# A change to a kernel

A Trainium2 kernel in raw Bass. Each change is traced through the code before it is run; then its result is given, and at the end why.

## The inputs

From the reference program:

~~~python
kernel_name = 'mk_audio_tower_d1_tok_audfeat768_r4_592173'
~~~

The reference program's inputs, by name, type and shape:

~~~text
x: float32 [8, 750, 192]
L0_tok_gamma: float32 [192]
L0_tok_beta: float32 [192]
L0_tok_w: float32 [192]
L0_tok_b: float32 [1]
L0_attn_qkv_w: float32 [576, 192]
L0_attn_qkv_b: float32 [576]
L0_attn_out_w: float32 [192, 192]
L0_attn_out_b: float32 [192]
L0_attn_rel_pos_emb: float32 [33, 16]
L0_ffn_w1: float32 [512, 192, 16]
L0_ffn_w2: float32 [192, 512, 16]
~~~

## The kernel

This version passes the check below. Parts that the changes do not touch are left out, as marked.

~~~python
import concourse.bass as bass
from concourse import mybir
from contextlib import ExitStack
F32 = mybir.dt.float32
F16 = mybir.dt.float16
BF16 = mybir.dt.bfloat16
I32 = mybir.dt.int32
U32 = mybir.dt.uint32
ALU = mybir.AluOpType
ACT = mybir.ActivationFunctionType
AX = mybir.AxisListType
B, N, D = 8, 750, 192
# ... lines 13 to 27 left out
TOK = B * T
UT = 3
UN = 128 * UT
UNITS = -(-TOK // UN)
TOKP = UNITS * UN
KT1 = D * CP // 128
MC = HID // 128
# ... lines 35 to 47 left out
def select_and_prepare(nc, sb, pb, sem, x, gamma, beta, w, bias, w1, w2, scores_dram, sorted_dram,
# ... lines 49 to 116 left out
    TURNS = list(turns())
# ... lines 118 to 127 left out
    first_turn = [next(i for i, t in enumerate(TURNS) if t[0] == p) for p in range(MC + 2)]
    last_turn = [max(i for i, t in enumerate(TURNS) if t[0] == p) for p in range(MC + 2)]
    with nc.Block() as block:
# ... lines 131 to 208 left out
        def _(pe):
            pe.wait_ge(ident_ready, 1)
            for i, (piece, f) in enumerate(TURNS):
                if i == first_turn[piece]:
# ... lines 213 to 330 left out
def attention(nc, sb, pb, sem, qkv_w, qkv_b, out_w, out_b, rel, sorted_dram, parts_dram, skew_dram, h2_dram,
# ... lines 332 to 433 left out
    E_JOBS = [("A", 0), ("A", 1), ("A", 2)] + [("O", i) for i in range(3)]
# ... lines 435 to 585 left out
    def norm_no(b, which):
        if which == 0:
            return 2 * b + 1
        return 2 * B + 1 if isinstance(b, int) and b == B - 1 else 2 * b + 4
# ... lines 590 to 668 left out
    def split_values(dve, chain, b, half, k):
        v = V[:, :, half * HALF:(half + 1) * HALF].rearrange("p j (h d) -> p j h d", d=HD)
        vs = [VS[:, :, half * NH2:(half + 1) * NH2, q * HD:(q + 1) * HD] for q in range(3)]
        if k == 0:
            if not (isinstance(b, int) and b == 0):
# ... lines 674 to 716 left out
    def load_band(sp, b, h):
# ... lines 718 to 720 left out
        if not (isinstance(b, int) and b * STEPS + (h - 1) * NT <= 0):
# ... lines 722 to 728 left out
    def load_tokens(sp, b):
        rows = sorted_dram[bass.ds(b * N, T), :] if not isinstance(b, int) else sorted_dram[b * N:b * N + T, :]
# ... lines 731 to 744 left out
    def store_results(sp, b):
        sp.wait_ge(xn_ready, norm_no(b, 1))
        for t, dram in ((h2, h2_dram), (xn, x2_dram)):
            first = (b + 1) * T
            rows = dram[bass.ds(first, T), :] if not isinstance(b, int) else dram[first:first + T, :]
# ... lines 750 to 774 left out
    with nc.Block() as block:
# ... lines 776 to 877 left out
        def _(act):
# ... lines 879 to 895 left out
            def turn(b, more):
# ... lines 897 to 913 left out
                if not more:
                    for k in range(3):
                        read_job(act, "A", k, jobs_before(b) + 6 + k, b)
# ... lines 917 to 919 left out
        def _(pe):
# ... lines 921 to 929 left out
            def turn(b, more):
                for n in range(STEPS + 2):
                    if n < STEPS:
                        pe_score(pe, b, n)
                    for kind, k, base, of in jobs_of(b, more):
                        if JOB_STEP[kind, k] == n:
                            if (kind, k) == ("A", 0):
# ... lines 937 to 1026 left out
def spline_layers(nc, sb, pb, sem, h2_dram, x2_dram, w2_dram, p2_dram, W1S, w1_unscale, ident, out):
    FN = 4 * UN
    ROUND4 = 1.5 * 2.0 ** 25
    A, BB = "A", "B"
    CH = [A, BB, 0, 1, 2, 3]
# ... lines 1032 to 1056 left out
    y_ready, t_ready, c_ready, d_ready, a_ready = [sem(n) for n in ("y3", "t3", "c3", "d3", "a3")]
    q_ready, sq_ready, q2_ready, p3_ready, q3_ready = [sem(n) for n in ("q3_", "sq3", "q23", "p33", "q33")]
    b_ready, hi_ready, lo_ready = [sem(n) for n in ("b3", "hi3", "lo3")]
    masked, basis_ready, group_used = sem("masked"), sem("basis_ready"), sem("group_used")
    l1_done, hid_ready, l2_done, low_ready, sum_ready, scaled, out_ready = [
        sem(n) for n in ("l1_done", "hid_ready", "l2_done", "low_ready", "sum_ready", "scaled3", "out_ready")]
    x_in, xb_ready, xt_done, xt_ready, h_in, stored = [
        sem(n) for n in ("x3_in", "xb_ready", "xt_done", "xt_ready", "h3_in", "stored")]
    half_ready, par_ready = sem("half_ready"), sem("par_ready")
    w2_in, p2_in, const3, stood = sem("w2_in"), sem("p2_in3"), sem("const3"), sem("stood3")
    def no(u, ch):
        if ch == A:
            return 0 if isinstance(u, int) and u == 0 else 6 * u - 4
        if ch == BB:
            return 1 if isinstance(u, int) and u == 0 else 6 * u - 3
        if isinstance(u, int) and u == UNITS:
            return 6 * u - 4 + ch
        return 6 * u - 2 + ch
    def group0(u, ch):
        if ch == A:
            return 0 if isinstance(u, int) and u == 0 else 22 * u - 16
        if ch == BB:
            return 4 if isinstance(u, int) and u == 0 else 22 * u - 12
        if isinstance(u, int) and u == UNITS:
            return 22 * u - 16 + 4 * ch
        return 22 * u - 10 + 4 * ch
    def groups(ch):
        return 2 if ch == BB else 4
    def slot(ch):
        return {A: 0, BB: 1}[ch] if isinstance(ch, str) else ch % 2
    def settle(eng):
        eng.sem_inc(stood, 1)
    def pe_x(pe, u, part):
        k = 2 * u + part
        if part == 0:
            pe.wait_ge(x_in, 16 * (u + 1))
        else:
            pe.wait_ge(xb_ready, u + 1)
        if not (isinstance(u, int) and k == 0):
            pe.wait_ge(xt_ready, k)
        for i in range(UT):
            src = x2l[:, i, 0:128] if part == 0 else xb[:, i, :, :].rearrange("p d a -> p (d a)")
            last = nc.tensor.transpose(PX[:, i * 128:(i + 1) * 128], src, ident[:, :])
        last.then_inc(xt_done, 1)
    def pe_l1(pe, u, ch):
        if ch == A and not (isinstance(u, int) and u == 0):
            pe.wait_ge(hid_ready, MC * u)
        e = slot(ch)
        for g in range(groups(ch)):
            pe.wait_ge(basis_ready, group0(u, ch) + g + 1)
            for r in range(4):
                k = 4 * g + r
                kt = k if ch == A else CP + k
                for m in range(MC):
                    o = L1[m][:, 0:UN]
                    last_k = ch == BB and k == 7
                    nc.tensor.matmul(o, W1S[:, kt, m, 0, :], E[:, e, 0, k, :], start=(kt == 0), stop=False)
                    nc.tensor.matmul(o, W1S[:, kt, m, 0, :], E[:, e, 1, k, :], start=False, stop=False)
                    last = nc.tensor.matmul(o, W1S[:, kt, m, 1, :], E[:, e, 0, k, :], start=False, stop=last_k)
            last.then_inc(group_used, 1)
        if ch == BB:
            pe.wait_ge(group_used, group0(u, ch) + groups(ch))
            pe.sem_inc(l1_done, 1)
    def pe_l2(pe, u, m):
        if m == 0 and not (isinstance(u, int) and u == 1):
            pe.wait_ge(sum_ready, u - 1)
        for g in range(4):
            pe.wait_ge(basis_ready, group0(u, m) + g + 1)
            for r in range(4):
                k = 4 * g + r
                for i in range(UT):
                    o = 512 * i
                    t = slice(128 * i, 128 * (i + 1))
                    w = W2S[:, m * CP + k, :, :].rearrange("p a n -> p (a n)")
                    last_k = m == MC - 1 and k == CP - 1
                    nc.tensor.matmul(L2[:, o:o + 2 * D], E[:, m % 2, 0, k, t], w, start=(m == 0 and k == 0),
                                     stop=False)
                    last = nc.tensor.matmul(L2[:, o + D:o + 2 * D], E[:, m % 2, 1, k, t], W2S[:, m * CP + k, 0, :],
                                            start=False, stop=last_k)
            last.then_inc(group_used, 1)
# ... lines 1137 to 1144 stand in the diff
        else:
# ... lines 1146 to 1151 stand in the diff
        dve.wait_ge(c_ready, n + 1)
        nc.vector.tensor_tensor(TT[:, :, :], TT[:, :, :], C16[:, slot(ch), :, :], ALU.subtract).then_inc(d_ready, 1)
    def front_2(dve, u, ch):
# ... lines 1155 to 1164 stand in the diff
    def mask(dve, u, ch, g):
        s = slot(ch)
        to = gB[:, g:g + 1] if ch == BB else 4.0 * g
        nc.vector.tensor_scalar(E[:, s, 1, 4 * g:4 * g + 4, :], C16[:, s, :, :], to, None, ALU.is_equal).then_inc(masked, 1)
    def buffer_free(dve, u, ch, g):
        if isinstance(u, int) and u == 0:
            return
        if isinstance(u, int) and u == 1 and isinstance(ch, str):
            before = (0, ch)
        else:
            before = {A: (u - 1, 2), BB: (u - 1, 3), 0: (u, A), 1: (u, BB), 2: (u, 0), 3: (u, 1)}[ch]
            if isinstance(u, int) and u == UNITS and ch in (0, 1):
                before = (u - 1, ch + 2)
        dve.wait_ge(group_used, group0(*before) + (g + 1 if g < groups(before[1]) else 0))
    def expand(dve, u, ch, g):
        s = slot(ch)
        if g == 0:
            dve.wait_ge(lo_ready, no(u, ch) + 1)
            buffer_free(dve, u, ch, 0)
            mask(dve, u, ch, 0)
        dve.wait_ge(masked, group0(u, ch) + g + 1)
        ks = slice(4 * g, 4 * g + 4)
        nc.vector.tensor_tensor(E[:, s, 0, ks, :], E[:, s, 1, ks, :], SH[:, s, :, :], ALU.mult)\
          .then_inc(half_ready, 1)
        if g + 1 < groups(ch):
            buffer_free(dve, u, ch, g + 1)
            mask(dve, u, ch, g + 1)
        dve.wait_ge(half_ready, group0(u, ch) + g + 1)
        nc.vector.tensor_tensor(E[:, s, 1, ks, :], E[:, s, 1, ks, :], SL[:, s, :, :], ALU.mult)\
          .then_inc(basis_ready, 1)
    def hidden(dve, u):
        dve.wait_ge(l1_done, u + 1)
        for m in range(MC):
            nc.vector.tensor_scalar(hid[:, m, :], L1[m][:, 0:UN], w1_unscale[:, m:m + 1], None, ALU.mult)\
              .then_inc(hid_ready, 1)
    def sums(dve, u):
        dve.wait_ge(low_ready, u + 1)
        nc.vector.tensor_tensor(low[:, :, :], l2v[:, :, 0:D], low[:, :, :], ALU.add).then_inc(sum_ready, 1)
    def dve_round(dve, front, back):
        if front:
            front_1(dve, *front)
        if back:
            expand(dve, *back, 0)
        if front:
            front_2(dve, *front)
        if back:
# ... lines 1211 to 1225 stand in the diff
        nc.scalar.activation(P2[:, :, :], TT[:, :, :], ACT.Square, bias=two[:, :], scale=-1.0).then_inc(sq_ready, 1)
        act.wait_ge(q_ready, n + 1)
# ... lines 1228 to 1233 stand in the diff
        act.wait_ge(xt_done, 2 * u + part + 1)
        if not (isinstance(u, int) and u == 0):
            act.wait_ge(y_ready, no(u - 1, A if part == 0 else BB) + 1 if not isinstance(u, int) or u > 1
                        else part + 1)
        nc.scalar.activation(xt[:, part, :], PX[:, 0:UN], ACT.Copy).then_inc(xt_ready, 1)
    def act_low(act, u):
        act.wait_ge(l2_done, u + 1)
        if not (isinstance(u, int) and u == 0):
            act.wait_ge(stored, 16 * 3 * u)
        nc.scalar.activation(low[:, :, :], l2v[:, :, D:2 * D], ACT.Copy).then_inc(low_ready, 1)
    def pool_chunk(pool, u, ch):
        n = no(u, ch)
        pool.wait_ge(q2_ready, n + 1)
        settle(pool)
        nc.gpsimd.tensor_tensor(Q2[:, :, :], Q2[:, :, :], QQ[:, :, :], ALU.mult).then_inc(q3_ready, 1)
        pool.wait_ge(hi_ready, n + 1)
        settle(pool)
        nc.gpsimd.tensor_tensor(SL[:, slot(ch), :, :], Q2[:, :, :], SH[:, slot(ch), :, :], ALU.subtract)\
          .then_inc(lo_ready, 1)
    def pool_x(pool, u):
        pool.wait_ge(x_in, 16 * (u + 1))
        if not (isinstance(u, int) and u == 0):
            pool.wait_ge(xt_done, 2 * u)
        settle(pool)
        nc.gpsimd.tensor_copy(xb[:, :, :, :], x2l[:, :, 128:D].unsqueeze(3).broadcast_to([128, UT, 64, 2]))\
          .then_inc(xb_ready, 1)
    def pool_out(pool, u):
        pool.wait_ge(sum_ready, u + 1)
        settle(pool)
        nc.gpsimd.tensor_tensor(low[:, :, :], low[:, :, :], p2row[:, :].unsqueeze(1).broadcast_to([128, UT, D]),
                                ALU.mult).then_inc(scaled, 1)
        pool.wait_ge(scaled, u + 1)
        pool.wait_ge(h_in, 16 * (u + 1))
        settle(pool)
        nc.gpsimd.tensor_tensor(low[:, :, :], low[:, :, :], h2l[:, :, :], ALU.add).then_inc(out_ready, 1)
    def rows_of(dram, u):
        rows = dram[bass.ds(u * UN, UN), :] if not isinstance(u, int) else dram[u * UN:(u + 1) * UN, :]
        return rows.rearrange("(i p) d -> p i d", p=128)
    def sp_x(sp, u):
        if not (isinstance(u, int) and u == 0):
            sp.wait_ge(xb_ready, u)
            settle(sp)
            sp.wait_ge(xt_done, 2 * u)
        sp.dma_start(x2l[:, :, :], rows_of(x2_dram, u)).then_inc(x_in, 16)
    def sp_h(sp, u):
        if not (isinstance(u, int) and u == 0):
            sp.wait_ge(out_ready, u)
        sp.dma_start(h2l[:, :, :], rows_of(h2_dram, u)).then_inc(h_in, 16)
    out_rows = out.rearrange("b t d -> (b t) d")
    def sp_out(sp, u):
        sp.wait_ge(out_ready, u + 1)
        for i in range(UT):
            n = min(128, TOK - (u * UN + 128 * i)) if isinstance(u, int) else 128
            lo = u * UN + 128 * i
            dst = out_rows[bass.ds(lo, n), :] if not isinstance(u, int) else out_rows[lo:lo + n, :]
            sp.dma_start(dst, low[0:n, i, :]).then_inc(stored, 16)
    def loop_units(eng, turn):
        turn(1)
        with eng.Fori(2, UNITS - 1) as u:
            turn(u)
        turn(UNITS - 1)
    def last_turn(u):
        return isinstance(u, int) and u == UNITS - 1
    def first_turn(u):
        return isinstance(u, int) and u == 1
    with nc.Block() as block:
        @block.sync
        def _(sp):
            sp.dma_start(p2row[:, :], p2_dram.partition_broadcast(128)).then_inc(p2_in, 16)
            sp_x(sp, 0)
            sp_h(sp, 0)
            sp.dma_start(W2S[:, :, :, :], w2_dram).then_inc(w2_in, 16)
            sp_x(sp, 1)
            def turn(u):
                if not last_turn(u):
                    sp_x(sp, u + 1)
                if not first_turn(u):
                    sp_out(sp, u - 2)
                    sp_h(sp, u - 1)
            loop_units(sp, turn)
            sp_out(sp, UNITS - 2)
            sp_h(sp, UNITS - 1)
            sp_out(sp, UNITS - 1)
            sp.wait_ge(stored, 16 * 3 * UNITS)
        @block.gpsimd
        def _(pool):
            for r in range(4):
                nc.gpsimd.memset(rbias[:, r:r + 1], 7.5 - r).then_inc(const3, 1)
            nc.gpsimd.memset(two[:, :], 2.0).then_inc(const3, 1)
            nc.gpsimd.iota(gB[:, :], pattern=[[4, 2]], base=0, channel_multiplier=8,
                           allow_small_or_imprecise_dtypes=True).then_inc(const3, 1)
            pool.wait_ge(p2_in, 16)
            pool_x(pool, 0)
            pool_chunk(pool, 0, A)
            pool_x(pool, 1)
            pool_chunk(pool, 0, BB)
            def turn(u):
                for ch in CH:
                    pool_chunk(pool, u, ch)
                    if ch == 0 and not first_turn(u):
                        pool_out(pool, u - 2)
                    if ch == 0 and not last_turn(u):
                        pool_x(pool, u + 1)
            loop_units(pool, turn)
            for m in range(MC):
                pool_chunk(pool, UNITS, m)
                if m == 1:
                    pool_out(pool, UNITS - 2)
            pool_out(pool, UNITS - 1)
        @block.scalar
        def _(act):
# ... lines 1345 to 1350 stand in the diff
            act_x(act, 1, 1)
            def turn(u):
                for ch in CH:
                    act_chunk(act, u, ch)
                    if ch == 0 and not first_turn(u):
                        act_low(act, u - 2)
                    if ch == 1 and not last_turn(u):
                        act_x(act, u + 1, 0)
                    if ch == 3 and not last_turn(u):
                        act_x(act, u + 1, 1)
            loop_units(act, turn)
            for m in range(MC):
                act_chunk(act, UNITS, m)
                if m == 1:
                    act_low(act, UNITS - 2)
            act_low(act, UNITS - 1)
        @block.tensor
        def _(pe):
            pe_x(pe, 0, 0)
            pe_x(pe, 0, 1)
            pe_l1(pe, 0, A)
            pe_x(pe, 1, 0)
            pe_x(pe, 1, 1)
            pe_l1(pe, 0, BB)
            pe.wait_ge(w2_in, 16)
            def turn(u):
                pe_l1(pe, u, A)
                pe_l1(pe, u, BB)
                if not last_turn(u):
                    pe_x(pe, u + 1, 0)
                pe_l2(pe, u, 0)
                if not last_turn(u):
                    pe_x(pe, u + 1, 1)
                for m in range(1, MC):
                    pe_l2(pe, u, m)
            loop_units(pe, turn)
            for m in range(MC):
                pe_l2(pe, UNITS, m)
        @block.vector
        def _(dve):
            dve.wait_ge(const3, 6)
            nc.vector.tensor_scalar(par[:, :], gB[:, :], 1.0, None, ALU.mult).then_inc(par_ready, 1)
            dve.wait_ge(par_ready, 1)
            nc.vector.tensor_scalar(par[:, :], par[:, :], 15, None, ALU.bitwise_and).then_inc(par_ready, 1)
# ... lines 1395 to 1410 stand in the diff
                for m in range(1, MC):
                    dve_round(dve, (u, m), (u, m - 1))
                hidden(dve, u)
            loop_units(dve, turn)
            dve_round(dve, (UNITS, 0), (UNITS - 1, 3))
            dve_round(dve, (UNITS, 1), (UNITS, 0))
            sums(dve, UNITS - 2)
            dve_round(dve, (UNITS, 2), (UNITS, 1))
            dve_round(dve, (UNITS, 3), (UNITS, 2))
            dve_round(dve, None, (UNITS, 3))
            sums(dve, UNITS - 1)
def program(nc, x, gamma, beta, w, bias, qkv_w, qkv_b, out_w, out_b, rel, w1, w2, out):
    scores_dram = nc.dram_tensor("scores_dram", (B, N), F32).ap()
    sorted_dram = nc.dram_tensor("sorted_dram", (B * N, D), F32).ap()
    w2_dram = nc.dram_tensor("w2_dram", (128, MC * CP, 2, D), F16).ap()
    parts_dram = nc.dram_tensor("parts_dram", (3, 3, 2, HALF, T), BF16).ap()
    skew_dram = nc.dram_tensor("skew_dram", (2, 128, NT, SKEW), F32).ap()
    h2_dram = nc.dram_tensor("h2_dram", (T + TOKP, D), F32).ap()
    x2_dram = nc.dram_tensor("x2_dram", (T + TOKP, D), F32).ap()
    p2_dram = nc.dram_tensor("p2_dram", (D,), F32).ap()
    with ExitStack() as whole:
        def keep(name, shape, dt):
            return whole.enter_context(nc.sbuf_tensor(name, shape, dt))
        ident = keep("ident", [128, 128], F32)
        W1S = keep("W1S", [128, KT1, MC, 2, 128], F16)
        w1_unscale = keep("w1_unscale", [128, MC], F32)
        with ExitStack() as ctx:
            sb = lambda name, shape, dt: ctx.enter_context(nc.sbuf_tensor(name, shape, dt))
            pb = lambda name, shape, dt: ctx.enter_context(nc.psum_tensor(name, shape, dt))
            sem = lambda name: ctx.enter_context(nc.semaphore(name))
            W2S = sb("W2S", [128, MC * CP, 2, D], F16)
            select_and_prepare(nc, sb, pb, sem, x, gamma, beta, w, bias, w1, w2, scores_dram, sorted_dram,
                               p2_dram, ident, W1S, W2S, w1_unscale, w2_dram)
        with ExitStack() as ctx:
            sb = lambda name, shape, dt: ctx.enter_context(nc.sbuf_tensor(name, shape, dt))
            pb = lambda name, shape, dt: ctx.enter_context(nc.psum_tensor(name, shape, dt))
            sem = lambda name: ctx.enter_context(nc.semaphore(name))
            attention(nc, sb, pb, sem, qkv_w, qkv_b, out_w, out_b, rel, sorted_dram, parts_dram, skew_dram,
                      h2_dram, x2_dram, ident)
        with ExitStack() as ctx:
            sb = lambda name, shape, dt: ctx.enter_context(nc.sbuf_tensor(name, shape, dt))
            pb = lambda name, shape, dt: ctx.enter_context(nc.psum_tensor(name, shape, dt))
            sem = lambda name: ctx.enter_context(nc.semaphore(name))
            spline_layers(nc, sb, pb, sem, h2_dram[T:, :], x2_dram[T:, :], w2_dram, p2_dram, W1S, w1_unscale, ident, out)
_INS = ['x', 'L0_tok_gamma', 'L0_tok_beta', 'L0_tok_w', 'L0_tok_b', 'L0_attn_qkv_w', 'L0_attn_qkv_b',
        'L0_attn_out_w', 'L0_attn_out_b', 'L0_attn_rel_pos_emb', 'L0_ffn_w1', 'L0_ffn_w2']
_OUTS = [((B, T, D), 'float32')]
def kernel(**inputs):
    import numpy as _np
    import concourse.bacc as _bacc
    from concourse import mybir as _mybir
    from concourse.bass_utils import run_bass_kernel_spmd as _run
    nc = _bacc.Bacc("TRN2", target_bir_lowering=False, num_devices=1)
    arrays, args = {}, []
    for name in _INS:
        a = _np.ascontiguousarray(inputs[name])
        arrays[f"in_{name}_dram"] = a
        args.append(nc.dram_tensor(f"in_{name}_dram", a.shape, _mybir.dt.from_np(a.dtype), kind="ExternalInput").ap())
    for i, (shape, dtype) in enumerate(_OUTS):
        dt = _mybir.dt.from_np(_np.dtype(dtype))
        args.append(nc.dram_tensor(f"out_{i}_dram", shape, dt, kind="ExternalOutput").ap())
    program(nc, *args)
    r = _run(nc, [arrays], core_ids=[0])
    got = tuple(r.results[0][f"out_{i}_dram"] for i in range(len(_OUTS)))
    return got[0]
~~~

## The check

Each version is built for the chip and then run in the instruction-level simulator with its race detector on. The run must end, and the outputs must be finite and agree with the reference within bounds. A version can fail by a data race, a semaphore race, a deadlock, NaN or inf, wrong values, a read of memory that it has not written, or a refusal by the build. The simulator fills memory that was never written with NaN and refuses most reads of bytes that still belong to an earlier tile.

## Change 1, to the kernel above

~~~diff
--- before.py
+++ after.py
@@ -1137,8 +1137,17 @@
         if m == MC - 1:
             pe.wait_ge(group_used, group0(u, m) + 4)
             pe.sem_inc(l2_done, 1)
-    def front_1(dve, u, ch):
-        n = no(u, ch)
+    def after(u, ch):
+        if ch == A:
+            return u, BB
+        if ch == BB:
+            return (1, A) if isinstance(u, int) and u == 0 else (u, 0)
+        if ch < MC - 1:
+            return u, ch + 1
+        if isinstance(u, int) and u >= UNITS - 1:
+            return (UNITS, 0) if u == UNITS - 1 else None
+        return u + 1, A
+    def clamp(dve, u, ch):
         if isinstance(ch, str):
             dve.wait_ge(xt_ready, 2 * u + (1 if ch == A else 2))
             src = xt[:, 0 if ch == A else 1, :]
@@ -1146,6 +1155,8 @@
             dve.wait_ge(hid_ready, MC * (u - 1) + ch + 1)
             src = hid[:, ch, :]
         nc.vector.tensor_scalar(Y[:, :], src, 8.0, -8.0, ALU.min, ALU.max).then_inc(y_ready, 1)
+    def front_1(dve, u, ch):
+        n = no(u, ch)
         dve.wait_ge(t_ready, n + 1)
         nc.vector.tensor_scalar(C16[:, slot(ch), :, :], TT[:, :, :], ROUND4, -ROUND4, ALU.add, ALU.add)\
           .then_inc(c_ready, 1)
@@ -1155,10 +1166,11 @@
         dve.wait_ge(a_ready, no(u, ch) + 1)
         nc.vector.tensor_scalar(QQ[:, :, :], TT[:, :, :], 1.0, -1.0, ALU.min, ALU.add).then_inc(q_ready, 1)
     def front_3(dve, u, ch):
-        n = no(u, ch)
-        dve.wait_ge(sq_ready, n + 1)
+        dve.wait_ge(sq_ready, no(u, ch) + 1)
         nc.vector.scalar_tensor_tensor(P2[:, :, :], TT[:, :, :], 2.0, P2[:, :, :], ALU.subtract, ALU.mult)\
           .then_inc(p3_ready, 1)
+    def front_4(dve, u, ch):
+        n = no(u, ch)
         dve.wait_ge(p3_ready, n + 1)
         dve.wait_ge(q3_ready, n + 1)
         nc.vector.tensor_tensor(Q2[:, :, :], Q2[:, :, :], P2[:, :, :], ALU.subtract).then_inc(b_ready, 1)
@@ -1211,15 +1223,24 @@
             expand(dve, *back, 1)
         if front:
             front_3(dve, *front)
-        if back:
-            for g in range(2, groups(back[1])):
-                expand(dve, *back, g)
-    def act_chunk(act, u, ch):
+            if after(*front):
+                clamp(dve, *after(*front))
+        if back and groups(back[1]) == 4:
+            expand(dve, *back, 2)
+        if front:
+            front_4(dve, *front)
+        if back and groups(back[1]) == 4:
+            expand(dve, *back, 3)
+    def act_shift(act, u, ch):
         n = no(u, ch)
         act.wait_ge(y_ready, n + 1)
+        if not (isinstance(u, int) and n == 0):
+            act.wait_ge(p3_ready, n)
         for r in range(4):
             ins = nc.scalar.activation(TT[:, r, :], Y[:, :], ACT.Identity, bias=rbias[:, r:r + 1], scale=INV_H)
         ins.then_inc(t_ready, 1)
+    def act_chunk(act, u, ch):
+        n = no(u, ch)
         act.wait_ge(d_ready, n + 1)
         nc.scalar.activation(TT[:, :, :], TT[:, :, :], ACT.Abs).then_inc(a_ready, 1)
         act.wait_ge(a_ready, n + 1)
@@ -1228,6 +1249,8 @@
         if not (isinstance(u, int) and n == 0):
             act.wait_ge(lo_ready, n)
         nc.scalar.activation(Q2[:, :, :], QQ[:, :, :], ACT.Square, scale=2.0).then_inc(q2_ready, 1)
+        if after(u, ch):
+            act_shift(act, *after(u, ch))
         act.wait_ge(b_ready, n + 1)
         nc.scalar.activation(SH[:, slot(ch), :, :], Q2[:, :, :], ACT.Copy).then_inc(hi_ready, 1)
     def act_x(act, u, part):
@@ -1345,6 +1368,7 @@
             act.wait_ge(const3, 6)
             act_x(act, 0, 0)
             act_x(act, 0, 1)
+            act_shift(act, 0, A)
             act_chunk(act, 0, A)
             act_chunk(act, 0, BB)
             act_x(act, 1, 0)
@@ -1395,16 +1419,16 @@
             dve.wait_ge(par_ready, 2)
             nc.vector.tensor_copy(gB[:, :], par[:, :]).then_inc(par_ready, 1)
             dve.wait_ge(par_ready, 3)
+            clamp(dve, 0, A)
             dve_round(dve, (0, A), None)
             dve_round(dve, (0, BB), (0, A))
             def turn(u):
                 if first_turn(u):
                     dve_round(dve, (u, A), (0, BB))
+                    hidden(dve, 0)
                 else:
                     dve_round(dve, (u, A), (u - 1, 3))
                 dve_round(dve, (u, BB), (u, A))
-                if first_turn(u):
-                    hidden(dve, 0)
                 dve_round(dve, (u, 0), (u, BB))
                 if not first_turn(u):
                     sums(dve, u - 2)
~~~

### Trace

1. The diff, hunk by hunk.
- `after(u, ch)` is new and names the chunk that follows. `clamp` takes over the xt/hid read, the Y write and the `y_ready` increment from `front_1`.
- `front_1` now starts at `wait_ge(t_ready, n + 1)` and touches TT and C16.
- `front_3` keeps `sq_ready` and the P2 write. `front_4` takes the waits on `p3_ready` and `q3_ready` and the Q2 write with `b_ready`.
- `dve_round` puts the next chunk's clamp after `front_3`, and `front_4` between `expand` 2 and 3.
- `act_shift` holds the four TT activations, with a new wait on `p3_ready`. `act_chunk` issues the next chunk's shift after `q2_ready`.
- The ACT prologue adds `act_shift(act, 0, A)`. The DVE prologue adds `clamp(dve, 0, A)`. `hidden(dve, 0)` moves to before round `(1, BB)`.

2. Is Y overwritten while ACT still reads it? Round n waits `t_ready` n+1 in `front_1`, and that increment rides on the fourth activation that reads Y. The next clamp follows on the same DVE queue. ACT is strict FIFO according to the Trainium skill's ScalarE/VectorE queue statement, and the increment fires on the last of the four. The Y overwrite is closed.

3. Is TT overwritten early? `act_shift` for number n waits `p3_ready` n, whose increment number n belongs to chunk n-1. That instruction, `scalar_tensor_tensor`, is the last reader of TT in chunk n-1. The QQ read of TT was met by ACT's wait on `q_ready`. The Square's read of TT finished before `sq_ready`, for which `front_3` waited. For n = 1, the wait is `p3_ready` 1, from chunk 0. Closed.

4. P2, QQ and Q2.
- P2 is rewritten by Square of chunk n+1. ACT reaches it after `b_ready` n+1, which the P2 reader in `front_4` raises. Closed.
- QQ is rewritten in `front_2` of the next round, after the wait on `q3_ready` n+1 in `front_4`, which is Pool's read of QQ. ACT's read of QQ for Q2 is covered too, since Pool waits on `q2_ready`. Closed.
- Q2 is written by ACT behind `lo_ready` n, as before.

5. Numbering of `y_ready`. Clamps run 0A, 0BB, 1A, 1BB, (1,0) and so on. `no` gives 0, 1, 2, 3, 4, so each clamp raises the count that its `act_shift` waits for. At the end, `after(UNITS-1, 3)` is `(UNITS, 0)`, with `no` = 6·UNITS-4, and (UNITS-1,3) is 6·UNITS-8+3 = 6·UNITS-5. Consecutive. `after(UNITS, 3)` is None, and both callers test it. In the loop `u` is no int, so `(u + 1, A)` is returned, which is what a middle trip needs.

6. Do the hid reads have a producer first? Clamp (1,0) sits in round (1,BB) and waits `hid_ready` 1. `hidden(dve, 0)` now comes just before that round on the same DVE queue. It needs `l1_done` 1, from `pe_l1(pe, 0, BB)`, which needs the basis of chunk 0BB. Its expansion is the back part of round (1,A), already issued. That position is consistent. For u = 2 the clamp (2,0) waits `hid_ready` MC+1, raised by `hidden(dve, 1)` at the end of turn 1. Closed.

7. Do the xt reads have a producer first in a middle trip? Clamp (u+1, A) sits in round (u, 3) and waits `xt_ready` 2(u+1)+1. The producer `act_x(act, u + 1, 0)` is issued after `act_chunk(act, u, 1)`, before chunk 2. The shift of (u+1, A) is inside `act_chunk(act, u, 3)`, later. Clamp (u+1, BB) sits in round (u+1, A). Its producer `act_x(act, u + 1, 1)` follows `act_chunk(act, u, 3)`, and the shift for it is inside `act_chunk(act, u + 1, A)`. Both orders hold.

8. Does the same hold in the prologue, which is written out by hand? ACT's order is `act_x(act, 0, 0)`, `act_x(act, 0, 1)`, `act_shift(act, 0, A)`, `act_chunk(act, 0, A)`, `act_chunk(act, 0, BB)`, `act_x(act, 1, 0)`, `act_x(act, 1, 1)`. Inside `act_chunk(act, 0, BB)`, `after(0, BB)` returns `(1, A)`. So `act_shift(act, 1, A)` is issued there, with n = no(1, A) = 6-4 = 2, and it waits `y_ready` 3.
- `y_ready` counts: clamp 0A gives 1, clamp 0BB gives 2 (in round (0,A)), and clamp (1,A) gives 3 (in round (0,BB)).
- Clamp (1,A) first runs `dve.wait_ge(xt_ready, 2 * u + (1 if ch == A else 2))` = 3.
- `xt_ready` counts: `act_x` (0,0) gives 1, (0,1) gives 2, (1,0) gives 3. The third is issued on ACT after `act_chunk(act, 0, BB)` ends.

9. Can anything else raise either count? The only increment of `xt_ready` is in `act_x`, on ACT. The only increment of `y_ready` is in `clamp`, on DVE. ACT stands at `y_ready` 3 with `xt_ready` at 2. DVE stands at `xt_ready` 3 with `y_ready` at 2. Neither wait can be met on any schedule. Before the change, DVE needed `xt_ready` 3 only in round (1,A), and chunk 0BB on ACT needed only `y_ready` 2, so the order was harmless.

10. Does something fail earlier? Chunk 0A: shift waits `y_ready` 1, with no `p3_ready` wait as n = 0. Clamp 0BB needs `xt_ready` 2, already raised. Shift 0BB needs `y_ready` 2 and `p3_ready` 1, both raised in round (0,A). `b_ready` 1 comes from `front_4`. In round (0,BB), C16 slot 1 is written while the back part masks from slot 0. DVE reaches its `front_3` normally, and `expand` 0 and 1 of chunk 0A come before the stuck clamp. No unordered pair was found up to this point, and the moved operands keep their engines and shapes.

11. Weighing. The steady-state rotation of buffers is closed by the waits in steps 2 to 7. The prologue contains a certain circular wait between ACT and DVE, met in the second chunk of the spline block. The forecast is a hang there.

Verdict before the run: it deadlocks (chance of passing: 2 in 100).

### Result

The version deadlocked.

~~~text
DeadlockException: Deadlock detected!
simulate(): machine quiescent with 44 timeline(s) still parked — deadlock:
  core 0 I-11120: parked on SemWait { wait: SyncWait { sync_type: semaphore, id: 193, ant_name: Some("xt_ready"), wait_mode: sem_ge_imm, wait_value: Some(3), wait_reg: None }, receive_overhead_ns: 7 }
  core 0 I-7430: parked on SemWait { wait: SyncWait { sync_type: semaphore, id: 192, ant_name: Some("xt_done"), wait_mode: sem_ge_imm, wait_value: Some(4), wait_reg: None }, receive_overhead_ns: 0 }
  core 0 I-7533: parked on SemWait { wait: SyncWait { sync_type: semaphore, id: 178, ant_name: Some("hi3"), wait_mode: sem_ge_imm, wait_value: Some(2), wait_reg: None }, receive_overhead_ns: 8 }
  core 0 I-7768: parked on SemWait { wait: SyncWait { sync_type: semaphore, id: 167, ant_name: Some("y3"), wait_mode: sem_ge_imm, wait_value: Some(3), wait_reg: None }, receive_overhead_ns: 4 }
  core 0 I-8280: parked on SemWait { wait: SyncWait { sync_type: semaphore, id: 181, ant_name: Some("basis_ready"), wait_mode: sem_ge_imm, wait_value: Some(3), wait_reg: None }, receive_overhead_ns: 29 }
[cut]
~~~

## Trying a fix

Steps 8 and 9 name the cycle: DVE parks on `xt_ready` 3, ACT on `y3` 3. PE's `basis_ready` 3 shows that `pe_x(pe, 1, 0)` must also precede `pe_l1(pe, 0, A)`. Likewise, clamp (UNITS, 0) needs `hidden(dve, UNITS - 1)` first. The message is cut.

~~~diff
--- before.py
+++ after.py
@@ -1371,6 +1371,6 @@
             act_shift(act, 0, A)
             act_chunk(act, 0, A)
+            act_x(act, 1, 0)
             act_chunk(act, 0, BB)
-            act_x(act, 1, 0)
             act_x(act, 1, 1)
             def turn(u):
@@ -1393,6 +1393,6 @@
             pe_x(pe, 0, 0)
             pe_x(pe, 0, 1)
+            pe_x(pe, 1, 0)
             pe_l1(pe, 0, A)
-            pe_x(pe, 1, 0)
             pe_x(pe, 1, 1)
             pe_l1(pe, 0, BB)
@@ -1434,6 +1434,10 @@
                     sums(dve, u - 2)
                 for m in range(1, MC):
+                    if last_turn(u) and m == MC - 1:
+                        dve.wait_ge(y_ready, no(u, m) + 1)
+                        hidden(dve, u)
                     dve_round(dve, (u, m), (u, m - 1))
-                hidden(dve, u)
+                if not last_turn(u):
+                    hidden(dve, u)
             loop_units(dve, turn)
             dve_round(dve, (UNITS, 0), (UNITS - 1, 3))
~~~

`xt_ready` 3 now needs only `xt_done` 3, `x_in` 32 and `y_ready` 1, none of which waits for chunk 0BB or for a group after the clamp. In the last turn `hidden` raises `hid_ready` before clamp (UNITS, 0), and the `y_ready` wait completes the last read of the old `hid`. Of the groups, `l1_done` UNITS needs only those expanded by round (u, 0). The remaining risk is an unordered pair in the new rotation; every count recounted closes, so a pass is likely. Chance of passing: 86 in 100.

The patched version passed the check.

The pass confirms the three moves together in the check, not on a chip (not run) and not each alone. It cures the fault and keeps the early clamps. In return, chunk 0BB on ACT now stands behind `act_x(act, 1, 0)`. "now needs only" is too narrow: ACT's earlier waits, among them `b_ready` 1, also count. No run tested the added `y_ready` wait alone.

## Why change 1 failed

A wait on an in-order queue blocks every increment behind it. The code's wait counts and issue order decide the case. The Trainium skill's page on hangs names unsatisfiable semaphore waits as a cause, so a chip would hang too (not run). Before the change, the xt read of (1, A) stood in round `(1, A)`, after all groups of chunk 0A had been expanded, and the clamp of `(UNITS, 0)` came after `hidden(dve, UNITS - 1)`.

The PE cycle has the same rule: with the clamp ahead of `expand` 2 and 3, `pe_l1(pe, 0, A)` cannot finish before it, so the transpose that the clamp needs cannot stand behind that call.

The last trip was not reached by the failing run. There the clamp of `(UNITS, 0)` in round `(UNITS - 1, 3)` waits for `hid_ready` MC·(UNITS - 1) + 1, and the earlier calls of `hidden` raise only MC·(UNITS - 1). A wait whose increment comes later on its own queue can never be met.

The trace in hindsight. The forecast was right. Steps 8 and 9 decided it, and the result bears them out.

The trace missed two further cycles. Step 8 stops at ACT's order and does not follow `act_x(act, 1, 0)` to its wait on `xt_done` 3. Step 6 tests `hid_ready` for the clamps of (1, 0) and (2, 0), and both findings hold. Step 5 names `(UNITS, 0)` for its number, but no step tests what its clamp waits for. The patched version has none of the three cycles.

The failing run agrees with the PE cycle. It stopped before the last trip, so the `hid_ready` cycle rests on the code alone.

To carry over. When a consumer is moved earlier on an in-order queue, follow its wait through every engine in the chain of producers, in the hand-written prologue and in the last trip as well as in the loop.
